# A change to a kernel

A Trainium2 kernel in Tile for eight cores. Each change is traced through the code before it is run; then its result is given, and at the end why.

## The inputs

From the reference program:

~~~python
kernel_name = 'mk_recurrent_d2_jaxref_r4_f5de78'
~~~

The reference program's inputs, by name, type and shape, before any split over the cores:

~~~text
L0_attn_x: bfloat16 [8, 512, 256]
L0_attn_w_qkv: bfloat16 [768, 256]
L0_attn_w_swiglu: bfloat16 [512, 256]
L0_attn_w_out: bfloat16 [256, 256]
L0_ffn_router_w1: bfloat16 [256, 128]
L0_ffn_router_w2: bfloat16 [128, 16]
L0_ffn_w1: bfloat16 [16, 256, 512]
L0_ffn_w2: bfloat16 [16, 256, 512]
L0_ffn_w3: bfloat16 [16, 512, 256]
L1_attn_ln_scale: bfloat16 [256]
L1_attn_ln_bias: bfloat16 [256]
L1_attn_wq: bfloat16 [256, 256]
L1_attn_wk: bfloat16 [256, 256]
L1_attn_wv: bfloat16 [256, 256]
L1_ffn_Wr: bfloat16 [256, 8]
L1_ffn_rb: bfloat16 [8]
L1_ffn_W1: bfloat16 [8, 256, 512]
L1_ffn_W2: bfloat16 [8, 512, 256]
L1_ffn_W3: bfloat16 [8, 256, 512]
L1_ffn_Ws1: bfloat16 [256, 512]
L1_ffn_Ws2: bfloat16 [512, 256]
L1_ffn_Ws3: bfloat16 [256, 512]
~~~

## The kernel

This version passes the check below. Parts that the changes do not touch are left out, as marked.

~~~python
import concourse.bass as bass
import concourse.tile as tile
from concourse import mybir
from concourse.libnrt import PhysicalAddress, logical_to_physical_core_id
from concourse.masks import make_identity
from concourse.replica_groups import get_dma_mask_from_physical
BF = mybir.dt.bfloat16
F32 = mybir.dt.float32
I32 = mybir.dt.int32
A = mybir.AluOpType
AF = mybir.ActivationFunctionType
AX = mybir.AxisListType
P = 128
def input_shard_spec():
    return {"L0_attn_x": (("core_a", "core_b", "hbm"), None, None)}
WHY = "counts, indices masked to 3 bits and a flag cannot leave their ranges"
class LazyWts:
    def __init__(self, lst, r):
        self.lst, self.r = lst, r
    def __getitem__(self, j):
        return self.lst[self.r][j]
def rev(ap, n):
    pat = [list(s) for s in ap.ap]
    return bass.AP(ap.tensor, ap.offset + (n - 1), [pat[0], [-1, n]])
def kernel(tc, ins, outs):
    nc = tc.nc
    V, S, T, G, SP = nc.vector, nc.scalar, nc.tensor, nc.gpsimd, nc.sync
    out = outs[0]
    ins = {k: v[:] for k, v in ins.items()}
    with tc.sbuf_pool(name="const", bufs=1) as cp, tc.sbuf_pool(name="work", bufs=1) as wp, tc.sbuf_pool(name="we", bufs=8) as wep:
        cur_pool = [wp]
        def W(shape, dt, name):
            return cur_pool[0].tile(shape, dt, name=name, tag=name)
        xt = W([P, 4, 256], BF, "xt")
        for h in range(2):
            SP.dma_start(
                out=xt[:, 2 * h : 2 * h + 2],
                in_=ins["L0_attn_x"][0, 256 * h : 256 * h + 256].rearrange("(i p) d -> p i d", p=P),
            )
        wq_r = cp.tile([P, 6, 256], BF, name="wq_r")
        SP.dma_start(out=wq_r[:], in_=ins["L0_attn_w_qkv"].rearrange("(j p) d -> p j d", p=P))
        rw1 = cp.tile([P, 2, 128], BF, name="rw1")
        SP.dma_start(out=rw1[:], in_=ins["L0_ffn_router_w1"].rearrange("(k p) f -> p k f", p=P))
        rw2 = cp.tile([P, 32], BF, name="rw2")
        V.memset(rw2[:], 0.0)
        SP.dma_start(out=rw2[:, 0:16], in_=ins["L0_ffn_router_w2"])
        wsg_r = cp.tile([P, 4, 256], BF, name="wsg_r")
        SP.dma_start(out=wsg_r[:], in_=ins["L0_attn_w_swiglu"].rearrange("(j p) d -> p j d", p=P))
        wo_r = cp.tile([P, 2, 256], BF, name="wo_r")
        SP.dma_start(out=wo_r[:], in_=ins["L0_attn_w_out"].rearrange("(j p) d -> p j d", p=P))
        ew = []
        def load_pair(s1_, s2_, s3_):
            ts = []
            for nm, s_, pat in (("w1s", s1_, 0), ("w2s", s2_, 0), ("w3s", s3_, 1)):
                n = s_.shape[0]
                t_ = wep.tile([P, 2, 1024], BF, name=nm, tag=nm)
                if pat == 0:
                    v_ = t_[:, 0:n].rearrange("p e (k f) -> p e k f", k=2)
                else:
                    v_ = t_[:, 0:n].rearrange("p e (k f) -> p e k f", k=4)
                SP.dma_start(out=v_, in_=s_.rearrange("e (k p) f -> p e k f", p=P))
                ts.append(v_)
            return ts
        for q in range(8):
            e = slice(2 * q, 2 * q + 2)
            ew.append(load_pair(ins["L0_ffn_w1"][e], ins["L0_ffn_w2"][e], ins["L0_ffn_w3"][e]))
        wqk = cp.tile([P, 2, 2, 256], BF, name="wqk")
        SP.dma_start(out=wqk[:, 0], in_=ins["L1_attn_wq"].rearrange("(k p) e -> p k e", p=P))
        SP.dma_start(out=wqk[:, 1], in_=ins["L1_attn_wk"].rearrange("(k p) e -> p k e", p=P))
        wv = cp.tile([P, 2, 256], BF, name="wv")
        SP.dma_start(out=wv[:], in_=ins["L1_attn_wv"].rearrange("(k p) e -> p k e", p=P))
        lnT = cp.tile([P, 2, 2], BF, name="lnT")
        with nc.allow_non_contiguous_dma("tiny"):
            SP.dma_start(out=lnT[:, 0], in_=ins["L1_attn_ln_scale"].rearrange("(k p) -> p k", p=P))
            SP.dma_start(out=lnT[:, 1], in_=ins["L1_attn_ln_bias"].rearrange("(k p) -> p k", p=P))
        lnTf = cp.tile([P, 2, 2], F32, name="lnTf")
        G.tensor_copy(lnTf[:], lnT[:])
        lnb = cp.tile([P, 2, 256], BF, name="lnb")
        SP.dma_start(out=lnb[:, 0], in_=ins["L1_attn_ln_scale"].partition_broadcast(P))
        SP.dma_start(out=lnb[:, 1], in_=ins["L1_attn_ln_bias"].partition_broadcast(P))
        rbb = cp.tile([P, 8], BF, name="rbb")
        SP.dma_start(out=rbb[:], in_=ins["L1_ffn_rb"].partition_broadcast(P))
        wr = cp.tile([P, 2, 8], BF, name="wr")
        SP.dma_start(out=wr[:], in_=ins["L1_ffn_Wr"].rearrange("(k p) e -> p k e", p=P))
        sw = load_pair(
            ins["L1_ffn_Ws1"].unsqueeze(0), ins["L1_ffn_Ws3"].unsqueeze(0), ins["L1_ffn_Ws2"].unsqueeze(0)
        )
        ident = cp.tile([P, P], BF, name="ident")
        make_identity(nc, ident[:])
        ones = cp.tile([P, P], BF, name="ones")
        V.memset(ones[:], 1.0)
        tri = cp.tile([P, P], BF, name="tri")
# ... lines 93 to 95 left out
        iota1 = cp.tile([P, 1, 64], BF, name="iota1")
        G.iota(iota1[:, 0, :], pattern=[[1, 64]], base=1, channel_multiplier=0, allow_small_or_imprecise_dtypes=True)
        S.preload_act_table_set("natural_log_exp_and_others")
        cst = cp.tile([P, 4], F32, name="cst")
# ... lines 100 to 102 left out
        hmask = cp.tile([P, 8], F32, name="hmask")
        V.tensor_reduce(hmask[:], ident[:].rearrange("p (h d) -> p h d", d=16), AX.X, A.add)
        rev7 = cp.tile([1, 8], F32, name="rev7")
        G.iota(rev7[:], pattern=[[-1, 8]], base=7, channel_multiplier=0, allow_small_or_imprecise_dtypes=True)
        mhalf = cp.tile([P, 16], F32, name="mhalf")
        V.memset(mhalf[:], -0.5)
        def rsq(o, i):
            G.tensor_tensor(out=o, in0=i, in1=mhalf[:, 0 : i.shape[-1]], op=A.pow)
        def ln_stats(src, name):
            st = W([P, 4, 6], F32, name + "st")
            mv = W([P, 4, 2], F32, name + "mv")
            for i in range(4):
                V.bn_stats(out=st[:, i], in_=src[:, i])
                V.bn_aggr(out=mv[:, i], in_=st[:, i])
            return mv
        with tc.psum_pool(name="ps0", bufs=8) as pp, tc.sbuf_pool(name="work0", bufs=1) as wp0, tc.sbuf_pool(
            name="rot0", bufs=2
        ) as rp:
            cur_pool[0] = wp0
            def PS(shape, dt=F32):
                return pp.tile(shape, dt, name="ps", tag="ps")
            with tc.manual_schedule(engines={mybir.EngineType.Activation}):
# ... lines 125 to 127 left out
                EPS = 1.1920929e-07
# ... lines 129 to 136 left out
                wqT = cp.tile([P, 2, 768], BF, name="wqT")
                wsgT = cp.tile([P, 2, 512], BF, name="wsgT")
                woT = cp.tile([P, 2, 256], BF, name="woT")
# ... lines 140 to 191 left out
                for ii in range(2):
                    vps = PS([P, 2, 256])
                    for h in range(2):
                        i = 2 * ii + h
                        qk = PS([P, 2, 256])
                        qks.append(qk)
                        for k in range(2):
                            T.matmul(
# ... lines 200 to 264 left out
                V.tensor_copy(tm[:], tmp_[:, 0:2])
                mtm = lambda i: tm[:, i % 2, 32 * (i // 2) : 32 * (i // 2) + 16]
                posp = PS([P, 4, 16])
                for i in range(4):
# ... lines 269 to 282 left out
                V.tensor_copy(tw[:], tmp2[:])
                wtm = lambda i: tw[:, i % 2, 32 * (i // 2) : 32 * (i // 2) + 16]
                Sel = W([P, 4, 16, 64], BF, "Sel")
                for hf in range(2):
# ... lines 287 to 297 left out
                for i in range(4):
# ... lines 299 to 302 left out
                    den = rp.tile([P, 256], F32, name="den", tag="den", bufs=4)
                    S.activation(den[:], cs[:, 0], AF.Ln, bias=cst[:, 0:1])
                    kvs = rp.tile([P, 256], BF, name="kvs", tag="kvs", bufs=4)
                    S.copy(kvs[:], cs[:, 1])
                    G.tensor_tensor(den[:], den[:], lnq[:, i], A.add)
                    dens.append((den, kvs))
                for i in range(4):
                    den, kvs = dens[i]
                    y1 = rp.tile([P, 256], BF, name="y1", tag="y1")
                    S.activation(y1[:], den[:], AF.Exp, scale=-1.0)
                    G.tensor_tensor(yy[:, i], kvs[:], y1[:], A.mult)
            with tc.manual_schedule(engines={mybir.EngineType.Activation, mybir.EngineType.PE}):
                xeT = W([P, 2, 1024], BF, "xeT")
                def GA(hf):
                    for k in range(2):
# ... lines 318 to 326 left out
                        if k == 0:
                            V.tensor_copy(xeT[:, k, hf * 512 : hf * 512 + 512], g[:])
                        else:
                            S.copy(xeT[:, k, hf * 512 : hf * 512 + 512], g[:])
                ST = W([P, 8, 4, 128], BF, "ST")
                def STH(hf):
                    ts = [PS([P, 2, 4, 128], BF) for _ in range(2)]
                    for i in range(4):
                        for q in range(4):
                            T.transpose(
                                ts[q // 2][:, q % 2, i],
                                Sel[:, i, 8 * hf + 2 * q : 8 * hf + 2 * q + 2].rearrange("p e j -> p (e j)"),
                                ident[:],
                            )
                    for a in range(2):
                        V.tensor_copy(ST[:, 4 * hf + 2 * a : 4 * hf + 2 * a + 2], ts[a][:])
                wsl = W([P, 8], F32, "wsl")
                def WS(hf):
# ... lines 345 to 359 left out
                def GU(q):
                    w1s, w2s, w3s = ew[q]
                    g = PS([P, 2, 4, 64])
                    u = PS([P, 2, 4, 64])
                    for dst, ws in ((g, w1s), (u, w2s)):
                        for eo in range(2):
                            e = 2 * q + eo
                            for fb in range(4):
                                for k in range(2):
                                    T.matmul(
                                        dst[:, eo, fb],
                                        ws[:, eo, k, fb * 128 : fb * 128 + 128],
                                        xeT[:, k, e * 64 : e * 64 + 64],
                                        start=k == 0,
                                        stop=k == 1,
                                    )
                    sg = rp.tile([P, 2, 4, 64], BF, name="sg0", tag="sg0")
                    S.activation(sg[:], g[:], AF.Silu)
                    hh = rp.tile([P, 2, 4, 64], BF, name="hh0", tag="hh0")
                    V.tensor_tensor(hh[:], sg[:], u[:], A.mult)
                    hhs[q] = hh
                def YY(q):
                    w3s = ew[q][2]
                    y = PS([P, 256])
                    for fb in range(4):
                        for eo in range(2):
                            T.matmul(
                                y[64 * eo : 64 * eo + 64],
                                hhs[q][:, eo, fb],
                                w3s[:, eo, fb],
                                start=fb == 0,
                                stop=fb == 3,
                            )
                    S.activation(Yw[:, q], y[:], AF.Copy, scale=wsl[:, q : q + 1])
                def CB(q):
                    for i in range(4):
                        T.matmul(
                            cmb[i // 2][:, i % 2],
                            ST[:, q, i],
                            Yw[:, q],
                            start=q == 0 and i % 2 == 0,
                            stop=q == 7 and i % 2 == 1,
                        )
                STH(0)
                GA(0)
                WS(0)
                GU(0)
                STH(1)
                GA(1)
                WS(1)
                yT = W([P, 2, 512], BF, "yT")
                t = PS([P, 2, 4, 128], BF)
                for i in range(4):
                    for k in range(2):
                        T.transpose(t[:, k, i], yy[:, i, k * 128 : k * 128 + 128], ident[:])
                S.copy(yT[:].rearrange("p k c -> p (k c)"), t[:].rearrange("p k i c -> p (k i c)"))
                GU(1)
                YY(0)
                zT = W([P, 2, 512], BF, "zT")
                for fb in range(2):
                    u = PS([P, 512])
                    g = PS([P, 512])
                    for k in range(2):
                        T.matmul(g[:], wsgT[:, k, 256 + fb * 128 : 384 + fb * 128], yT[:, k], start=k == 0, stop=k == 1)
                    for k in range(2):
                        T.matmul(u[:], wsgT[:, k, fb * 128 : fb * 128 + 128], yT[:, k], start=k == 0, stop=k == 1)
                    th = rp.tile([P, 512], BF, name="th5", tag="th5")
                    S.activation(th[:], g[:], AF.Silu)
                    V.tensor_tensor(zT[:, fb], th[:], u[:], A.mult)
                cmb = [PS([P, 2, 256]) for _ in range(2)]
                GU(2)
                CB(0)
                YY(1)
                GU(3)
                CB(1)
                YY(2)
                s0 = W([P, 4, 256], BF, "s0")
                for ii in range(2):
                    o = PS([P, 2, 256])
                    for h in range(2):
                        i = 2 * ii + h
                        for k in range(2):
                            T.matmul(o[:, h], zT[:, k, i * 128 : i * 128 + 128], woT[:, k], start=k == 0, stop=k == 1)
                    V.tensor_tensor(s0[:, 2 * ii : 2 * ii + 2], o[:], xn[:, 2 * ii : 2 * ii + 2], A.add)
                for q in range(4, 9):
                    if q < 8:
                        GU(q)
                    CB(q - 2)
                    YY(q - 1)
                CB(7)
                x1 = wp.tile([P, 4, 256], F32, name="x1")
                for ii in range(2):
                    th = rp.tile([P, 2, 256], BF, name="th6", tag="th6")
                    S.activation(th[:], cmb[ii][:], AF.Silu)
                    b = rp.tile([P, 2, 256], BF, name="b6", tag="b6")
                    V.tensor_tensor(b[:], th[:], s0[:, 2 * ii : 2 * ii + 2], A.mult)
                    V.tensor_tensor(x1[:, 2 * ii : 2 * ii + 2], b[:], xt[:, 2 * ii : 2 * ii + 2], A.add)
                S.preload_act_table_set("natural_log_exp_and_others")
        with tc.sbuf_pool(name="work1", bufs=1) as wp1, tc.sbuf_pool(name="rot1", bufs=2) as rp:
            cur_pool[0] = wp1
            xn1 = W([P, 4, 256], BF, "xn1")
            zn = W([P, 4, 256], BF, "zn")
            xn2 = W([P, 4, 256], BF, "xn2")
            x1T = W([P, 2, 512], BF, "x1T")
            x2T = W([P, 2, 512], BF, "x2T")
            qT = W([P, 2, 512], BF, "qT")
            kT = W([P, 2, 512], BF, "kT")
            va = W([P, 4, 16, 32], BF, "va")
            qm = W([P, 16, 512], BF, "qm")
            w8 = W([P, 4, 8], F32, "w8")
            wsel = W([P, 4, 8], F32, "wsel")
            yacc = W([P, 4, 256], F32, "yacc")
            att = W([P, 4, 256], BF, "att")
            flgi = W([1, 32], I32, "flgi")
            G.memset(va[:], 1.0)
            with tc.psum_pool(name="psc", bufs=2) as pc, tc.psum_pool(name="psf", bufs=4) as pf:
                def PF(shape, dt=F32):
                    return pf.tile(shape, dt, name="pf", tag="pf")
                def expert(wts, chunks, fac, silu=False):
                    hT = rp.tile([P, 4, 512], BF, name="hT1", tag="hT1")
                    def up(fb):
                        g = PF([P, 512])
                        u = PF([P, 512])
                        for k in range(2):
                            T.matmul(g[:], wts[1][:, k, fb * 128 : fb * 128 + 128], x1T[:, k], start=k == 0, stop=k == 1)
                        for k in range(2):
                            T.matmul(u[:], wts[0][:, k, fb * 128 : fb * 128 + 128], x1T[:, k], start=k == 0, stop=k == 1)
                        th = rp.tile([P, 512], BF, name="th7", tag="th5")
                        if silu:
                            S.activation(th[:], g[:], AF.Silu)
                            a = th
                        else:
                            S.activation(th[:], g[:], AF.Tanh, scale=0.5)
                            a = rp.tile([P, 512], BF, name="a7", tag="a5")
                            V.scalar_tensor_tensor(a[:], th[:], 1.0, g[:], A.add, A.mult)
                        V.tensor_tensor(hT[:, fb], a[:], u[:], A.mult)
                    def down(ii):
                        y = PF([P, 2, 256])
                        for h in range(2):
                            i = 2 * ii + h
                            for fb in range(4):
                                T.matmul(
                                    y[:, h], hT[:, fb, i * 128 : i * 128 + 128], wts[2][:, fb], start=fb == 0, stop=fb == 3
                                )
                        for h in range(2):
                            i = 2 * ii + h
                            if fac is None:
                                V.tensor_scalar(yacc[:, i], y[:, h], 0.5, None, A.mult)
                            else:
                                V.scalar_tensor_tensor(yacc[:, i], y[:, h], fac(i), yacc[:, i], A.mult, A.add)
                    for fb in range(4):
                        chunks.append(lambda fb=fb: up(fb))
                    for ii in range(2):
                        chunks.append(lambda ii=ii: down(ii))
                def max_attention():
                    with tc.For_i(0, 16, 1) as hh:
                        qh = rp.tile([16, 2, 512], BF, name="qh", tag="qh", bufs=1)
                        for a in range(2):
                            ps = PF([16, 512])
                            for k in range(2):
                                T.matmul(
                                    ps[:], wqk[:, a, k, bass.ds(hh * 16, 16)], x2T[:, k], start=k == 0, stop=k == 1
                                )
                            V.tensor_copy(qh[:, a], ps[:])
                        for i in range(4):
                            ps = PF([P, 512])
                            T.matmul(ps[:], qh[:, 0, i * 128 : i * 128 + 128], qh[:, 1], start=True, stop=True)
                            nm = rp.tile([P, 4], F32, name="nm", tag="nm", bufs=1)
                            V.tensor_reduce(nm[:, 0:1], ps[:], AX.X, A.max)
                            V.tensor_scalar(nm[:, 1:2], nm[:, 0:1], -1.0 / 16, None, A.mult)
                            pr = rp.tile([P, 512], BF, name="pr", tag="pr", bufs=1)
                            S.activation(
                                pr[:], ps[:], AF.Exp, bias=nm[:, 1:2], scale=1.0 / 16, accum_out=nm[:, 2:3]
                            )
                            V.reciprocal(nm[:, 3:4], nm[:, 2:3])
                            t = PF([P, 4, 128], BF)
                            for kt in range(4):
                                T.transpose(t[:, kt], pr[:, kt * 128 : kt * 128 + 128], ident[:])
                            pt = rp.tile([P, 4, 128], BF, name="pt", tag="pt", bufs=1)
                            V.tensor_copy(pt[:], t[:])
                            o = PF([P, 16])
                            for kt in range(4):
                                T.matmul(
                                    o[:],
                                    pt[:, kt],
                                    va[:, kt, bass.ds(hh, 1), 0:16].rearrange("p h d -> p (h d)"),
                                    start=kt == 0,
                                    stop=kt == 3,
                                )
                            V.tensor_scalar(att[:, i, bass.ds(hh * 16, 16)], o[:], nm[:, 3:4], None, A.mult)
                mv1 = ln_stats(x1, "l1")
                vv1 = W([P, 8], F32, "vv1")
# ... lines 552 to 555 left out
                with tc.manual_schedule(engines={mybir.EngineType.Activation, mybir.EngineType.PE}):
# ... lines 557 to 582 left out
                    def proj(g):
                        for dst, a in ((qT, 0), (kT, 1)):
# ... lines 585 to 589 left out
                            if a:
                                S.copy(dst[:, g], ps[:])
                            else:
                                V.tensor_copy(dst[:, g], ps[:])
                        for j in range(8):
                            (G if g and j > 3 else V).tensor_scalar(
                                qm[:, 8 * g + j], qT[:, g], hmask[:, j : j + 1], None, A.mult
                            )
# ... lines 598 to 603 left out
                    def step(g, kt, hp_):
                        if hp_ == 0:
                            pts[g, kt] = rp.tile([P, 4, 512], BF, name="pts", tag="pts", bufs=6)
                        sc = pc.tile([P, 2, 512], F32, name="sc", tag="sc")
                        for a in range(2):
                            T.matmul(
                                sc[:, a],
                                kT[:, g // 2, kt * 128 : kt * 128 + 128],
                                qm[:, 4 * g + 2 * hp_ + a],
                                start=True,
                                stop=True,
                            )
                        S.activation(pts[g, kt][:, 2 * hp_ : 2 * hp_ + 2], sc[:], AF.Exp, scale=1.0 / 16)
                    def pv(g):
                        oT = PF([P, 512])
                        for kt in range(4):
                            for h in range(4):
                                T.matmul(
                                    oT[32 * h : 32 * h + 32],
                                    va[:, kt, 4 * g + h],
                                    pts[g, kt][:, h],
                                    start=kt == 0,
                                    stop=kt == 3,
                                    tile_position=(0, 32 * h),
                                )
                        os_ = rp.tile([P, 512], BF, name="os", tag="os")
                        V.tensor_copy(os_[:], oT[:])
                        return os_
                    def pv2(g, os_):
                        t = PF([P, 4, 4, 32], BF)
                        for i in range(4):
                            T.transpose(
                                t[:, i].rearrange("p h d -> p (h d)"), os_[:, i * 128 : i * 128 + 128], ident[:]
                            )
                        rd = rp.tile([P, 4, 4, 1], F32, name="rd", tag="rd")
                        V.reciprocal(rd[:], t[:, :, :, 16:17])
                        V.tensor_tensor(
                            att[:, :, 64 * g : 64 * g + 64].rearrange("p q (a d) -> p q a d", a=4),
                            t[:, :, :, 0:16],
                            rd[:].to_broadcast([P, 4, 4, 16]),
                            A.mult,
                        )
                    steps = [(g, kt, hp_) for g in range(4) for kt in range(4) for hp_ in range(2)]
                    step(*steps[0])
                    step(*steps[1])
                    tx = [PF([P, 4, 128], BF) for _ in range(2)]
                    for i in range(4):
                        for k in range(2):
                            T.transpose(tx[k][:, i], xn1[:, i, k * 128 : k * 128 + 128], ident[:])
                    for k in range(2):
                        V.tensor_copy(x1T[:, k], tx[k][:].rearrange("p i c -> p (i c)"))
                    lp = PF([P, 4, 8])
                    for i in range(4):
                        for k in range(2):
                            T.matmul(lp[:, i], x1T[:, k, i * 128 : i * 128 + 128], wr[:, k], start=k == 0, stop=k == 1)
                    sel = W([P, 4, 8], F32, "sel")
                    raw = W([P, 4, 8], F32, "raw")
                    V.tensor_scalar(raw[:], lp[:], 1.0 / 16, None, A.mult)
                    V.tensor_tensor(sel[:], raw[:], rbb[:].unsqueeze(1).to_broadcast([P, 4, 8]), A.add)
                    v8 = W([P, 4, 8], F32, "v8")
                    for i in range(4):
                        V.max(v8[:, i], sel[:, i])
                    mk1 = W([P, 4, 8], BF, "mk1")
                    V.tensor_tensor(mk1[:], sel[:], v8[:, :, 1:2].to_broadcast([P, 4, 8]), A.is_ge)
                    def vproj():
                        for ii in range(2):
                            ps = PF([P, 2, 16, 16])
                            for h in range(2):
                                i = 2 * ii + h
                                for k in range(2):
                                    T.matmul(
                                        ps[:, h].rearrange("p h d -> p (h d)"),
                                        x2T[:, k, i * 128 : i * 128 + 128],
                                        wv[:, k],
                                        start=k == 0,
                                        stop=k == 1,
                                    )
                            V.tensor_copy(va[:, 2 * ii : 2 * ii + 2, :, 0:16], ps[:])
                    def guard():
                        qkm = W([P, 4], F32, "qkm")
                        V.tensor_reduce(qkm[:, 0:2], qT[:], AX.X, A.max, apply_absolute_value=True)
                        V.tensor_reduce(qkm[:, 2:4], kT[:], AX.X, A.max, apply_absolute_value=True)
                        V.tensor_tensor(qkm[:, 0:2], qkm[:, 0:2], qkm[:, 2:4], A.mult)
                        bnd = PF([1, 2, 8])
                        for g in range(2):
                            T.matmul(bnd[:, g], qkm[:, g : g + 1], hmask[:], start=True, stop=True)
                        bm = W([1, 2], F32, "bm")
                        V.tensor_reduce(bm[:, 0:1], bnd[:].rearrange("p g h -> p (g h)"), AX.X, A.max)
                        V.tensor_scalar(bm[:, 0:1], bm[:, 0:1], 60.0 * 16, -1.0, A.is_le, A.mult)
                        V.tensor_scalar(bm[:, 1:2], bm[:, 0:1], 1.0, None, A.add)
                        V.tensor_copy(flgi[:, 16:17], bm[:, 1:2])
                    rk = []
                    R = {}
                    def load_expert(e):
                        ts = []
                        for nm, s_, n in (("w1s", "W1", 2), ("w2s", "W3", 2), ("w3s", "W2", 4)):
                            t_ = wep.tile([P, 2, 1024], BF, name=nm, tag=nm)
                            v_ = t_[:, 0].rearrange("p (k f) -> p k f", k=n)
                            SP.dma_start(
                                out=v_,
                                in_=ins["L1_ffn_" + s_][bass.ds(e, 1)].rearrange("e (k p) f -> p (e k) f", p=P),
                            )
                            ts.append(v_)
                        return ts
                    def routing():
                        cnt = PF([1, 32])
                        T.matmul(cnt[:], ones[:, 0:1], mk1[:].rearrange("p i e -> p (i e)"), start=True, stop=True)
                        key = W([1, 8], F32, "key")
                        V.tensor_reduce(key[:], cnt[:].rearrange("p (i e) -> p e i", e=8), AX.X, A.add)
                        V.scalar_tensor_tensor(key[:], key[:], 8.0, rev7[:], A.mult, A.add)
                        key8 = W([1, 8], F32, "key8")
                        V.max(key8[:], key[:])
                        V.tensor_copy(flgi[:, 0:8], key8[:])
                        V.tensor_scalar(flgi[:, 8:16], flgi[:, 0:8], 7, 7, A.bitwise_and, A.bitwise_xor)
                        tt = W([P, 4, 8], F32, "tt")
                        V.tensor_scalar(tt[:], mk1[:], 1.0, 1e30, A.subtract, A.mult)
                        V.tensor_tensor(tt[:], tt[:], raw[:], A.add)
                        m1 = W([P, 4], F32, "m1")
                        V.tensor_reduce(m1[:], tt[:], AX.X, A.max)
                        V.tensor_tensor(tt[:], tt[:], m1[:].unsqueeze(2).to_broadcast([P, 4, 8]), A.subtract)
                        p8 = W([P, 4, 8], F32, "p8")
                        S.activation(p8[:], tt[:], AF.Exp)
                        sm1 = W([P, 4], F32, "sm1")
                        V.tensor_reduce(sm1[:], p8[:], AX.X, A.add)
                        V.reciprocal(sm1[:], sm1[:])
                        V.tensor_scalar(sm1[:], sm1[:], 0.5, None, A.mult)
                        V.tensor_tensor(w8[:], p8[:], sm1[:].unsqueeze(2).to_broadcast([P, 4, 8]), A.mult)
                        _, idx = nc.values_load_multi_w_load_instructions(
                            flgi[:, 8:16], engines=[mybir.EngineType.SP, mybir.EngineType.DVE], min_val=0, max_val=7, skip_runtime_bounds_check_because=WHY
                        )
                        rk.extend(load_expert(idx[r]) for r in range(4))
                        R["idx"] = idx
                        for r in range(8):
                            V.tensor_scalar(
                                wsel[:, :, r : r + 1], w8[:, :, bass.ds(idx[r], 1)], 1.0 if r < 2 else 2.0, None, A.mult
                            )
                    fills = [vproj]
                    expert([w_[:, 0] for w_ in sw], fills, None)
                    fills.insert(2, routing)
                    fills.insert(6, lambda: proj(1))
                    for r in range(2):
                        expert(LazyWts(rk, r), fills, lambda i, r=r: wsel[:, i, r : r + 1])
                    fills.append(guard)
                    osd = {}
                    n0 = 2
                    rest = steps[n0:]
                    done = 0
                    for n, s_ in enumerate(rest):
                        step(*s_)
                        want = (n + 1) * len(fills) // len(rest)
                        while done < want:
                            fills[done]()
                            done += 1
                        g, kt, hp_ = s_
                        if g > 0 and kt == 0 and hp_ == 1:
                            osd[g - 1] = pv(g - 1)
                        if g > 0 and kt == 1 and hp_ == 0:
                            pv2(g - 1, osd[g - 1])
                    for i in range(4):
                        G.tensor_tensor(xn2[:, i], zn[:, i], lnb[:, 0], A.mult)
                        G.tensor_tensor(xn2[:, i], xn2[:, i], lnb[:, 1], A.add)
                    pv2(3, pv(3))
                    _, keys = nc.values_load_multi_w_load_instructions(
                        flgi[:, 0:8], min_val=0, max_val=8191, skip_runtime_bounds_check_because=WHY
                    )
                    _, unsafe = nc.values_load_multi_w_load_instructions(
                        flgi[:, 16:17], min_val=0, max_val=1, skip_runtime_bounds_check_because=WHY
                    )
                def run_expert(wts, fac):
                    fl = []
                    expert(wts, fl, fac, silu=True)
                    for f in fl:
                        f()
                with tc.If(unsafe[0] > 0):
                    max_attention()
                with tc.If(keys[2] > 7):
                    run_expert(rk[2], lambda i: wsel[:, i, 2:3])
                    with tc.If(keys[3] > 7):
                        run_expert(rk[3], lambda i: wsel[:, i, 3:4])
                        with tc.If(keys[4] > 7):
                            for r in range(4, 8):
                                run_expert(load_expert(R["idx"][r]), lambda i, r=r: wsel[:, i, r : r + 1])
            mine = W([P, 4, 256], BF, "xn1")
            s1 = W([P, 4, 256], BF, "zn")
            for ii in range(2):
                sl = slice(2 * ii, 2 * ii + 2)
                V.tensor_tensor(s1[:, sl], att[:, sl], xn2[:, sl], A.add)
                th = rp.tile([P, 2, 256], BF, name="th8", tag="th6")
                S.activation(th[:], yacc[:, sl], AF.Silu)
                b = rp.tile([P, 2, 256], BF, name="b8", tag="b6")
                V.tensor_tensor(b[:], th[:], s1[:, sl], A.mult)
                V.tensor_tensor(mine[:, sl], b[:], x1[:, sl], A.add)
            every = [wep.tile([P, 2, 1024], BF, name="w1s", tag="w1s") for _ in range(4)]
            slot = lambda r, ii: every[r // 2][:, r % 2, 512 * ii : 512 * ii + 512]
            def store(r, ii, ap):
                SP.dma_start(
                    out=out[r, 256 * ii : 256 * ii + 256].rearrange("(i p) d -> p i d", p=P),
                    in_=ap.rearrange("p (i d) -> p i d", i=2),
                )
            mine_f = [mine[:, 2 * ii : 2 * ii + 2].rearrange("p i d -> p (i d)") for ii in range(2)]
            with tc.collective(replica_groups=[list(range(8))], shared_outs=[e[:] for e in every], sems=14) as cc_:
                for arm in tc.SwitchCoreId([mybir.EngineType.Pool, mybir.EngineType.SP], n=512):
                    r = arm.logical % 8
                    phys = lambda k: logical_to_physical_core_id(arm.logical - r + k, arm.node_id_4)
                    if r:
                        pa = PhysicalAddress.from_phys(phys(0), node_id=arm.node_id_4)
                        for ii in range(2):
                            cc_.remote_dma(
                                slot(r, ii),
                                mine_f[ii],
                                remote_sem=cc_.sems[2 * r - 2 + ii],
                                pid=pa.pnc,
                                routing_id=pa.rid,
                                dma_engine_mask=get_dma_mask_from_physical(phys(r), phys(0)),
                            )
                    else:
                        cc_.wait_entry_barrier(synchronizes=[e[:] for e in every])
                        for ii in range(2):
                            store(0, ii, mine_f[ii])
                            for s in range(1, 8):
                                n_eng = bin(get_dma_mask_from_physical(phys(s), phys(0))).count("1")
                                cc_.wait_inc(cc_.sems[2 * s - 2 + ii], n_eng, acquire=[slot(s, ii)])
                                store(s, ii, slot(s, ii))
~~~

## The check

Each version is built for the chip and then run in the instruction-level simulator with its race detector on. The run must end, and the outputs must be finite and agree with the reference within bounds. A version can fail by a data race, a semaphore race, a deadlock, NaN or inf, wrong values, a read of memory that it has not written, or a refusal by the build. The simulator fills memory that was never written with NaN and refuses most reads of bytes that still belong to an earlier tile. Tile gives a tile its slot at its first write; tiles of one tag take their slots in the order in which the code first writes them, while other ready work may be reordered; a deadlock over slots is found when the kernel is built.

## Change 1, to the kernel above

~~~diff
--- before.py
+++ after.py
@@ -1,3 +1,4 @@
+import contextlib
 import concourse.bass as bass
 import concourse.tile as tile
 from concourse import mybir
@@ -455,8 +456,14 @@
                     V.tensor_tensor(b[:], th[:], s0[:, 2 * ii : 2 * ii + 2], A.mult)
                     V.tensor_tensor(x1[:, 2 * ii : 2 * ii + 2], b[:], xt[:, 2 * ii : 2 * ii + 2], A.add)
                 S.preload_act_table_set("natural_log_exp_and_others")
-        with tc.sbuf_pool(name="work1", bufs=1) as wp1, tc.sbuf_pool(name="rot1", bufs=2) as rp:
+        with tc.sbuf_pool(name="work1", bufs=1) as wp1, tc.sbuf_pool(
+            name="rot1", bufs=2
+        ) as rp, contextlib.ExitStack() as es:
             cur_pool[0] = wp1
+            every = [wep.tile([P, 2, 1024], BF, name=nm, tag=nm) for nm in ("w1s", "w2s") * 2]
+            cc_ = es.enter_context(
+                tc.collective(replica_groups=[list(range(8))], shared_outs=[e[:] for e in every], sems=14)
+            )
             xn1 = W([P, 4, 256], BF, "xn1")
             zn = W([P, 4, 256], BF, "zn")
             xn2 = W([P, 4, 256], BF, "xn2")
@@ -694,17 +701,20 @@
                         V.tensor_copy(flgi[:, 16:17], bm[:, 1:2])
                     rk = []
                     R = {}
-                    def load_expert(e):
-                        ts = []
-                        for nm, s_, n in (("w1s", "W1", 2), ("w2s", "W3", 2), ("w3s", "W2", 4)):
-                            t_ = wep.tile([P, 2, 1024], BF, name=nm, tag=nm)
-                            v_ = t_[:, 0].rearrange("p (k f) -> p k f", k=n)
-                            SP.dma_start(
-                                out=v_,
-                                in_=ins["L1_ffn_" + s_][bass.ds(e, 1)].rearrange("e (k p) f -> p (e k) f", p=P),
-                            )
-                            ts.append(v_)
-                        return ts
+                    def load_experts(es_):
+                        ts = [wep.tile([P, 2, 1024], BF, name=nm, tag=nm) for nm in ("w1s", "w2s", "w3s")]
+                        res = []
+                        for a, e in enumerate(es_):
+                            vs_ = []
+                            for t_, s_, n in zip(ts, ("W1", "W3", "W2"), (2, 2, 4)):
+                                v_ = t_[:, a].rearrange("p (k f) -> p k f", k=n)
+                                SP.dma_start(
+                                    out=v_,
+                                    in_=ins["L1_ffn_" + s_][bass.ds(e, 1)].rearrange("e (k p) f -> p (e k) f", p=P),
+                                )
+                                vs_.append(v_)
+                            res.append(vs_)
+                        return res
                     def routing():
                         cnt = PF([1, 32])
                         T.matmul(cnt[:], ones[:, 0:1], mk1[:].rearrange("p i e -> p (i e)"), start=True, stop=True)
@@ -731,7 +741,7 @@
                         _, idx = nc.values_load_multi_w_load_instructions(
                             flgi[:, 8:16], engines=[mybir.EngineType.SP, mybir.EngineType.DVE], min_val=0, max_val=7, skip_runtime_bounds_check_because=WHY
                         )
-                        rk.extend(load_expert(idx[r]) for r in range(4))
+                        rk.extend(load_experts(idx[0:2]) + load_experts(idx[2:4]))
                         R["idx"] = idx
                         for r in range(8):
                             V.tensor_scalar(
@@ -781,8 +791,9 @@
                     with tc.If(keys[3] > 7):
                         run_expert(rk[3], lambda i: wsel[:, i, 3:4])
                         with tc.If(keys[4] > 7):
-                            for r in range(4, 8):
-                                run_expert(load_expert(R["idx"][r]), lambda i, r=r: wsel[:, i, r : r + 1])
+                            for r in (4, 6):
+                                for a, wts in enumerate(load_experts(R["idx"][r : r + 2])):
+                                    run_expert(wts, lambda i, r=r + a: wsel[:, i, r : r + 1])
             mine = W([P, 4, 256], BF, "xn1")
             s1 = W([P, 4, 256], BF, "zn")
             for ii in range(2):
@@ -793,34 +804,34 @@
                 b = rp.tile([P, 2, 256], BF, name="b8", tag="b6")
                 V.tensor_tensor(b[:], th[:], s1[:, sl], A.mult)
                 V.tensor_tensor(mine[:, sl], b[:], x1[:, sl], A.add)
-            every = [wep.tile([P, 2, 1024], BF, name="w1s", tag="w1s") for _ in range(4)]
             slot = lambda r, ii: every[r // 2][:, r % 2, 512 * ii : 512 * ii + 512]
             def store(r, ii, ap):
-                SP.dma_start(
+                (S if r % 2 else SP).dma_start(
                     out=out[r, 256 * ii : 256 * ii + 256].rearrange("(i p) d -> p i d", p=P),
                     in_=ap.rearrange("p (i d) -> p i d", i=2),
                 )
             mine_f = [mine[:, 2 * ii : 2 * ii + 2].rearrange("p i d -> p (i d)") for ii in range(2)]
-            with tc.collective(replica_groups=[list(range(8))], shared_outs=[e[:] for e in every], sems=14) as cc_:
-                for arm in tc.SwitchCoreId([mybir.EngineType.Pool, mybir.EngineType.SP], n=512):
-                    r = arm.logical % 8
-                    phys = lambda k: logical_to_physical_core_id(arm.logical - r + k, arm.node_id_4)
-                    if r:
-                        pa = PhysicalAddress.from_phys(phys(0), node_id=arm.node_id_4)
-                        for ii in range(2):
-                            cc_.remote_dma(
-                                slot(r, ii),
-                                mine_f[ii],
-                                remote_sem=cc_.sems[2 * r - 2 + ii],
-                                pid=pa.pnc,
-                                routing_id=pa.rid,
-                                dma_engine_mask=get_dma_mask_from_physical(phys(r), phys(0)),
-                            )
-                    else:
-                        cc_.wait_entry_barrier(synchronizes=[e[:] for e in every])
-                        for ii in range(2):
-                            store(0, ii, mine_f[ii])
-                            for s in range(1, 8):
-                                n_eng = bin(get_dma_mask_from_physical(phys(s), phys(0))).count("1")
-                                cc_.wait_inc(cc_.sems[2 * s - 2 + ii], n_eng, acquire=[slot(s, ii)])
-                                store(s, ii, slot(s, ii))
+            for arm in tc.SwitchCoreId(
+                [mybir.EngineType.Pool, mybir.EngineType.SP, mybir.EngineType.Activation], n=512
+            ):
+                r = arm.logical % 8
+                phys = lambda k: logical_to_physical_core_id(arm.logical - r + k, arm.node_id_4)
+                if r:
+                    pa = PhysicalAddress.from_phys(phys(0), node_id=arm.node_id_4)
+                    for ii in range(2):
+                        cc_.remote_dma(
+                            slot(r, ii),
+                            mine_f[ii],
+                            remote_sem=cc_.sems[2 * r - 2 + ii],
+                            pid=pa.pnc,
+                            routing_id=pa.rid,
+                            dma_engine_mask=get_dma_mask_from_physical(phys(r), phys(0)),
+                        )
+                else:
+                    cc_.wait_entry_barrier(synchronizes=[e[:] for e in every])
+                    for ii in range(2):
+                        store(0, ii, mine_f[ii])
+                        for s in range(1, 8):
+                            n_eng = bin(get_dma_mask_from_physical(phys(s), phys(0))).count("1")
+                            cc_.wait_inc(cc_.sems[2 * s - 2 + ii], n_eng, acquire=[slot(s, ii)])
+                            store(s, ii, slot(s, ii))
~~~

### Trace

1. The hunks in order.
 - `import contextlib`, and an `ExitStack` named `es` joined to the `work1`/`rot1` with-statement.
 - `every` moves from the end of the kernel to the start of `work1`. Its tags go from four `w1s` to `w1s, w2s, w1s, w2s`. `tc.collective(... sems=14)` is entered there.
 - `load_expert(e)` becomes `load_experts(es_)`: one tile per tag `w1s/w2s/w3s` holds two experts, in halves 0 and 1.
 - `routing` loads `idx[0:2]` and `idx[2:4]`. The innermost `If` loads pairs for r = 4 and 6.
 - `store` issues odd r from `S`, even r from `SP`.
 - `SwitchCoreId` adds Activation. Its body moves out one indent, since the collective is already open.

2. Slots of tag `w1s` (bufs=8). Do the earlier `every` tiles leave the later loads without a slot? First writes in code order are: `ew` 8 tiles, `sw` 1, `every` 2 (at collective entry, if that counts as the write), `rk` 2, inner `If` 2. That is 15 tiles. After the `ew` tiles die, the longest-lived set is `sw` 1 + `every` 2 + `rk` 2 + `If` 2 = 7, and 7 ≤ 8. The same sum holds for `w2s`. For `w3s` it is 1 + 2 + 2 = 5. No later load has to wait for `every`, which dies only at the end.

3. Can `every` itself wait on something that comes after it? The tenth and eleventh `w1s` tiles need two dead `ew` tiles besides the one `sw` takes. Their last readers are `GU(q)` for `w1s` and `w2s`. All eight `GU` calls stand in the `ps0` section, before the new entry, and none depends on the collective. No cycle forms. If the slot were instead taken only at the final remote writes, seven or fewer tiles would still be alive, so that reading also fits.

4. Could a peer write into core 0's `every` while core 0 still uses those bytes for an expert? On core 0 `every` owns its slots from entry until the collective closes, and `rk` and the `If` loads are placed in others. The bytes were previously read by core 0's `GU` matmuls. The ready signal for `shared_outs=[e[:] for e in every]` depends on the slot being free, so it follows those reads. The sender writes `slot(r, ii)` with `cc_.remote_dma`, whose source `mine_f[ii]` comes at the very end of the sender's own work. The addresses on both cores come from one program, whose arms differ only at the end, so they agree.

5. Geometry of `slot`. `every[r // 2][:, r % 2, 512*ii : 512*ii+512]`: r=1 gives `every[0]` half 1, r=4 gives `every[2]` half 0, r=7 gives `every[3]` half 1. Four tiles of [P, 2, 1024] cover r = 0..7, and the ranges 0..511 and 512..1023 are disjoint. Semaphores 2r-2+ii run from 0 (r=1, ii=0) to 13 (r=7, ii=1): 14 of them, one sender half each. No wait can be met by another sender's increments.

6. `load_experts`, first trip: `idx[0:2]`, a=0. `t_[:, 0]` is [P, 1024]. For `W1` n=2 gives k=2, f=512; for `W2` n=4 gives k=4, f=256. These are the shapes that `expert` indexes (`wts[1][:, k, fb*128...]` up to 512, `wts[2][:, fb]` of 256). a=1 writes the other 1024 elements. Each returned list has the order W1, W3, W2, as before. `res` has two entries, so `rk` gets four, in order 0, 1, 2, 3. `LazyWts(rk, r)` reads `rk[0]` and `rk[1]`, only when its fill runs, after `routing` at position 2. The index registers are loaded for SP and DVE, and the loads are SP DMAs.

7. Are both halves written before being read? Each half has its own DMA ahead of the matmuls in program order, and Tile tracks the tile's accesses. The pair tile stays live until its last reader. For `rk[2]`/`rk[3]` that reader is inside the `If` blocks, where `rk[2]` and `rk[3]` were read before too. Nothing reads a half that lacks a DMA.

8. Inner `If`: r=4 yields a=0,1 → `wsel` columns 4, 5; r=6 yields 6, 7. `lambda i, r=r + a` binds its default at creation and `run_expert` runs at once, so late binding does no harm. The routing loop fills all eight `wsel` columns.

9. Stores from Activation. The Trainium skill states that plain DMAs may be issued from SP or ACT through HWDGE, so `S.dma_start` SBUF to DRAM is legal. Is Activation allowed within the arm? The new list names `mybir.EngineType.Activation`. Order after arrival: `cc_.wait_inc(..., acquire=[slot(s, ii)])` records the acquisition of the slot, and the store reads that slot, so Tile can order the store on whichever engine issues it. The two queues write different `out[r, ...]` rows, so their lack of mutual order is harmless. `store(0, ii, mine_f[ii])` stays on SP and reads `mine`, written by V.

10. A collective open across `tc.If` and the `For_i` of `max_attention`. The loop's back edge resets semaphores. Could that touch the 14 semaphores? Tile resets the semaphores it uses for the loop's own ordering, while `cc_.sems` is held by the collective and not waited on in the loop. The printed lines do not show the builder's handling of that, and the Trainium skill does not say. This stays open as a risk of a build refusal or of a reset meeting an early remote increment, with no line here pointing to it.

11. Barriers. `wait_entry_barrier` remains, on core 0 only and before its stores. Entry on every core depends on that core's own layer-0 work and on no peer's sends or stores, so core 0 cannot wait on a core that waits for core 0 at entry. At exit, `es` was entered last and closes first, before `rp` and `wp1`, so `mine` in `wp1` outlives the collective. The later `wep` close is outside too.

12. Crossbar transposes beside remote writes would be a hazard by the Trainium skill's page on debugging hangs. The printed transposes are all `T.transpose` on the PE, and no DMA transpose is printed, so the longer open window meets none.

13. Weighing. No certain fault was found: slots fit at 7 of 8, shapes agree, and semaphores have one sender each. The riskiest new access is a remote write into core 0's `every` after an early ready signal. It is closed by the early `shared_outs=[e[:] for e in every]`, which keeps those slots from the expert loads. The remaining doubt is the collective held open over runtime control flow. The forecast is a pass.

Verdict before the run: it passes the check (chance of passing: 79 in 100).

### Result

The version passed the check.

## Why change 1 passed

A near version deadlocked:

~~~text
concourse.bass_interp.DeadlockException: Deadlock detected!
Tile w1s_2030 (needed by I-1909, BassTileConditionalBlock from kernel.py::786) is waiting for a slot of tag 'w1s' (without tag= or offset=, a tile's tag is its name) of pool 'we' (bufs=8); only 6 of that tag's slots are held (by w1s_1083, w1s_1084, w1s_1085, w1s_1086, w1s_1311, w1s_1317), but this control-flow block can't start until as many are free as its body uses.
If the tiles on a line above must be live at the same time, raise bufs= for their tag or give some of them another tag.
[cut]
~~~

From that version to this one:

~~~diff
--- before.py
+++ after.py
@@ -461,5 +461,5 @@
         ) as rp, contextlib.ExitStack() as es:
             cur_pool[0] = wp1
-            every = [wep.tile([P, 2, 1024], BF, name="w1s", tag="w1s") for _ in range(4)]
+            every = [wep.tile([P, 2, 1024], BF, name=nm, tag=nm) for nm in ("w1s", "w2s") * 2]
             cc_ = es.enter_context(
                 tc.collective(replica_groups=[list(range(8))], shared_outs=[e[:] for e in every], sems=14)
@@ -702,15 +702,18 @@
                     rk = []
                     R = {}
-                    def load_expert(e):
-                        ts = []
-                        for nm, s_, n in (("w1s", "W1", 2), ("w2s", "W3", 2), ("w3s", "W2", 4)):
-                            t_ = wep.tile([P, 2, 1024], BF, name=nm, tag=nm)
-                            v_ = t_[:, 0].rearrange("p (k f) -> p k f", k=n)
-                            SP.dma_start(
-                                out=v_,
-                                in_=ins["L1_ffn_" + s_][bass.ds(e, 1)].rearrange("e (k p) f -> p (e k) f", p=P),
-                            )
-                            ts.append(v_)
-                        return ts
+                    def load_experts(es_):
+                        ts = [wep.tile([P, 2, 1024], BF, name=nm, tag=nm) for nm in ("w1s", "w2s", "w3s")]
+                        res = []
+                        for a, e in enumerate(es_):
+                            vs_ = []
+                            for t_, s_, n in zip(ts, ("W1", "W3", "W2"), (2, 2, 4)):
+                                v_ = t_[:, a].rearrange("p (k f) -> p k f", k=n)
+                                SP.dma_start(
+                                    out=v_,
+                                    in_=ins["L1_ffn_" + s_][bass.ds(e, 1)].rearrange("e (k p) f -> p (e k) f", p=P),
+                                )
+                                vs_.append(v_)
+                            res.append(vs_)
+                        return res
                     def routing():
                         cnt = PF([1, 32])
@@ -739,5 +742,5 @@
                             flgi[:, 8:16], engines=[mybir.EngineType.SP, mybir.EngineType.DVE], min_val=0, max_val=7, skip_runtime_bounds_check_because=WHY
                         )
-                        rk.extend(load_expert(idx[r]) for r in range(4))
+                        rk.extend(load_experts(idx[0:2]) + load_experts(idx[2:4]))
                         R["idx"] = idx
                         for r in range(8):
@@ -789,6 +792,7 @@
                         run_expert(rk[3], lambda i: wsel[:, i, 3:4])
                         with tc.If(keys[4] > 7):
-                            for r in range(4, 8):
-                                run_expert(load_expert(R["idx"][r]), lambda i, r=r: wsel[:, i, r : r + 1])
+                            for r in (4, 6):
+                                for a, wts in enumerate(load_experts(R["idx"][r : r + 2])):
+                                    run_expert(wts, lambda i, r=r + a: wsel[:, i, r : r + 1])
             mine = W([P, 4, 256], BF, "xn1")
             s1 = W([P, 4, 256], BF, "zn")
~~~

The easiest place to break is the slots of tag `w1s` (`bufs=8`) once the collective opens early. `every` then stays live across the `If` blocks, down to the remote writes and stores.

The near version's message gives the rule here: this control-flow block cannot start until as many `w1s` slots are free as its body makes new tiles. Six were held there. By count these are likely the four `every` tiles and those of `rk[2]` and `rk[3]`. That left two free, while `for r in range(4, 8)` with one `load_expert` each makes four `w1s` tiles in the body. The `every` tiles end after the block, so waiting frees none of them.

Two edits remove this. `("w1s", "w2s") * 2` leaves two `every` tiles on each tag. `load_experts` puts two experts in one tile through `t_[:, a]`, so `rk[2]` and `rk[3]` share a tile and the body makes two per tag. At the block 2 + 1 are held, five are free and two are needed; `w2s` counts the same, and `w3s` holds one.

By this count either edit alone would fit, at 8 or 7 of 8 (not run). In the starting kernel `every` was made after the blocks, so two held plus four was 6. At the stores, `acquire=[slot(s, ii)]` makes each read wait for its count.

On a chip. No chip run of this version is shown, and a pass in the simulator leaves that open.

The trace in hindsight. The forecast was right. Step 2 decided it, adding the block's own tiles to the live ones, but its total is false: "the longest-lived set is `sw` 1 + `every` 2 + `rk` 2 + `If` 2 = 7". At the block `sw` and the first `rk` tile have had their last readers, so it is 2 + 1 + 2 = 5. At `routing` it is 1 + 2 + 2 = 5. Once the `ew` tiles are dead, `w3s` peaks at 3, not "1 + 2 + 2 = 5", and "7 of 8" in step 13 repeats the error; the margin was wider. The trace did not state the block-start rule. Step 4's tie between the ready signal and the free slot was a guess. Step 10's doubt is settled for the build; whether the `max_attention` branch ran is not shown.

To carry over. When a collective's shared buffers are made live earlier, across conditional blocks, count for each tag of those buffers the tiles held at each block's start plus all the tiles its body makes, against `bufs`.
